# A change to a kernel

A Trainium2 kernel in raw Bass for eight cores. Each change is traced through the code before it is run; then its result is given, and at the end why.

## The inputs

From the reference program:

~~~python
kernel_name = 'mk_seq_preln_d1_jaxref_r2_bf8abe'
_drawn_inputs = setup_inputs
def setup_inputs(seed: int=0):
    np.random.seed(seed)
    _w = jnp.asarray
    def _L0_attn_setup():
        import jax, jax.numpy as jnp
        import numpy as np
        import math
        B, T, E, H = (4, 1024, 512, 16)
        D = E // H
        rng = jax.random.key(seed)
        k1, k2, k3, k4, k5 = jax.random.split(rng, 5)
        scale_w = 1.0 / math.sqrt(E)
        return {'query': jax.random.normal(k1, (B, T, E), jnp.float32), 'key': jax.random.normal(k2, (B, T, E), jnp.float32), 'value': jax.random.normal(k3, (B, T, E), jnp.float32), 'in_proj_weight': jax.random.normal(k4, (3 * E, E), jnp.float32) * scale_w, 'out_proj_weight': jax.random.normal(k5, (E, E), jnp.float32) * scale_w}
    _L0_attn_in = _L0_attn_setup()
    def _L0_ffn_setup():
        import jax, jax.numpy as jnp
        import numpy as np
        from jax import lax
        T, B, I, M, O = (128, 64, 512, 512, 512)
        def _xavier(key, shape):
            fan_out, fan_in = shape
            limit = float(np.sqrt(6.0 / (fan_in + fan_out)))
            return jax.random.uniform(key, shape, jnp.float32, -limit, limit)
        key = jax.random.key(seed)
        ks = jax.random.split(key, 9)
        x = jax.random.normal(ks[0], (T, B, I), jnp.float32)
        return {'x': x, 'wf': _xavier(ks[1], (M, I)), 'uf': _xavier(ks[2], (M, M)), 'bf': jnp.zeros((M,), jnp.float32), 'wi': _xavier(ks[3], (M, I)), 'ui': _xavier(ks[4], (M, M)), 'bi': jnp.zeros((M,), jnp.float32), 'wc': _xavier(ks[5], (M, I)), 'uc': _xavier(ks[6], (M, M)), 'bc': jnp.zeros((M,), jnp.float32), 'wo': _xavier(ks[7], (O, I)), 'uo': _xavier(ks[8], (O, M)), 'bo': jnp.zeros((O,), jnp.float32), 'in_c': jnp.zeros((M,), jnp.float32)}
    _L0_ffn_in = _L0_ffn_setup()
    _d = {'L0_attn_query': _L0_attn_in['query'], 'L0_attn_key': _L0_attn_in['key'], 'L0_attn_value': _L0_attn_in['value'], 'L0_attn_in_proj_weight': _L0_attn_in['in_proj_weight'], 'L0_attn_out_proj_weight': _L0_attn_in['out_proj_weight'], 'L0_ffn_wf': _L0_ffn_in['wf'], 'L0_ffn_uf': _L0_ffn_in['uf'], 'L0_ffn_bf': _L0_ffn_in['bf'], 'L0_ffn_wi': _L0_ffn_in['wi'], 'L0_ffn_ui': _L0_ffn_in['ui'], 'L0_ffn_bi': _L0_ffn_in['bi'], 'L0_ffn_wc': _L0_ffn_in['wc'], 'L0_ffn_uc': _L0_ffn_in['uc'], 'L0_ffn_bc': _L0_ffn_in['bc'], 'L0_ffn_wo': _L0_ffn_in['wo'], 'L0_ffn_uo': _L0_ffn_in['uo'], 'L0_ffn_bo': _L0_ffn_in['bo'], 'L0_ffn_in_c': _L0_ffn_in['in_c']}
    _x0 = _d['L0_attn_query']
    _d['L0_attn_query'] = jax.random.normal(jax.random.fold_in(jax.random.key(seed), 1), (8, 1024, 512), dtype=_x0.dtype)
    del _x0
    return _d
def setup_inputs(seed=0):
    import zlib
    import numpy as np
    out = dict(_drawn_inputs(seed))
    spreads = {'L0_ffn_bf': (0.0, 0.795),
     'L0_ffn_bi': (0.0, 0.713),
     'L0_ffn_bc': (0.0, 0.1),
     'L0_ffn_bo': (0.0, 0.1),
     'L0_ffn_in_c': (0.0, 0.8)}
    factors = {}
    for name, (base, spread) in spreads.items():
        noise = np.random.default_rng([zlib.crc32(name.encode()), seed]).standard_normal(out[name].shape)
        drawn = base * np.exp(spread * noise) if base else spread * noise
        out[name] = jnp.asarray(drawn.astype(out[name].dtype))
    for name, factor in factors.items():
        out[name] = (out[name] * factor).astype(out[name].dtype)
    return out
~~~

## The kernel

This version passes the check below. Parts that the changes do not touch are left out, as marked.

~~~python
from contextlib import ExitStack
import numpy as np
import concourse.bass as bass
from concourse import mybir
ALU = mybir.AluOpType
ACT = mybir.ActivationFunctionType
AX_X = mybir.AxisListType.X
F32 = mybir.dt.float32
F16 = mybir.dt.float16
BF16 = mybir.dt.bfloat16
U32 = mybir.dt.uint32
CORES = 8
P = 128
B, T, E = 8, 1024, 512
H, D = 16, 32
NQ = T // CORES
TT = T // P
OWN = NQ // TT
EC = E // P
HG = P // D
NG = H // HG
GROUPS = B * NG
UNITS = TT
HALF = T // 2
HL = 2
PASSES = ((0, 0), (0, 1), (1, 0))
MAX_PIECES = (("early", 0), ("early", 2), ("late", 0), ("early", 1), ("early", 3), ("late", 1))
# ... lines 28 to 30 left out
VW = 2 * D + 1
GATES = 3
LN_EPS = 1e-5
EXPONENT = 0x7F800000
W_TOP = 4.0
FF_TOP = 4096.0
# ... lines 37 to 42 stand in the diff
FF_ORDER = ("wo", "wf", "wi", "uf", "ui", "wc", "uc", "uo")
FF = len(FF_ORDER)
OF_STATE = [int(name[0] == "u") for name in FF_ORDER]
PIECES = FF * EC
STACK_DMAS = 3 * HG
# ... lines 48 to 55 left out
KEYS_AT = {0: ((0, 0), (0, 1)), 1: ((1, 0),), 2: ((1, 1),)}
# ... lines 57 to 73 left out
def normalisation():
# ... lines 75 to 77 left out
    for b in range(2, B):
# ... lines 79 to 84 left out
        put(later + MOMENTS_IN_AT, "moments_in", b)
        for e, first in enumerate(chunks):
            put(start + (LOAD_FIRST_AT[e] if e < 2 else chunks[e - 2] + LOAD_AFTER), "load_chunk", b, e)
# ... lines 88 to 90 left out
def timeline():
    steps = []
    def add(*step):
        steps.append(step)
    def keys(n, half):
        for part in range(2):
            add("keys", n, half, part)
# ... lines 98 to 105 left out
    def first_tiles(half, *stages):
        for t in range(half * TT // 2, (half + 1) * TT // 2):
# ... lines 108 to 121 left out
    keys(0, 0)
# ... lines 123 to 127 left out
    add("keys_low", 0, 0)
    first_tiles(1, "first_turn", "first_copy")
    add("fill_ones", 0)
    keys(0, 1)
# ... lines 132 to 137 stand in the diff
    for pair in range(TT // 2):
        add("token_stats", 1, pair)
    add("token_moments", 1)
    add("queries_low", 0)
    add("moments_in", 1)
    add("masks")
    add("second_loads")
    keys(1, 0)
    keys(1, 1)
    add("weight_tops", 3)
    add("weight_split", 3)
    add("keys_low", 1, 0)
    add("fill_probabilities")
    for t in range(TT):
# ... lines 152 to 155 left out
        second_batch(t - TT)
        for part in range(2):
            add("values_in", 0, t, part)
        if t == TT - 1:
# ... lines 160 to 165 stand in the diff
            add("max_chunk", 0, 2 * (t - 2))
            add("max_chunk", 0, 2 * (t - 2) + 1)
    add("values_low", 0, TT - 1)
    later = normalisation()
    tops, splits, lows = list(range(PIECES)), list(range(PIECES)), []
# ... lines 171 to 181 stand in the diff
                second_batch(u)
# ... lines 183 to 195 stand in the diff
                if (g, u) == (0, 7):
# ... lines 197 to 204 stand in the diff
                add("queries_low", b + 1)
            for stage, at in TAIL.items():
                if b and (g, u) == at:
                    add(stage, b - 1)
# ... lines 209 to 214 left out
            if u == 7 and n + 1 < GROUPS:
# ... lines 216 to 228 left out
            for step in ENDING.get((GROUPS - n, u), ()):
                add(*step)
    for u in range(UNITS - LAG, UNITS):
        add("values", GROUPS - 1, u)
    add("heads_copy", GROUPS - 1)
# ... lines 234 to 267 left out
def work_uses():
    uses = {}
    for stage, *at in TIMELINE:
        if stage in ("first_turn", "queries", "max_rows", "heads_turn", "project_out", "ln2_turn", "output_x", "output_c",
                     "piece_reduce", "piece_scale") or \
                stage in ("keys", "values_in") and at[-1] == 1:
            key = (stage, *(at[:-1] if stage in ("keys", "values_in") else at))
            uses[key] = len(uses)
    return uses
USE = work_uses()
FILLED_BY = list(USE)
def build(nc, a):
    with ExitStack() as ctx:
        ctx.enter_context(nc.allow_non_contiguous_dma(reason="means and scales of 8 tokens a partition"))
        def sb(name, shape, dt):
            return ctx.enter_context(nc.sbuf_tensor(name, shape, dt))
        def sem(name):
            return ctx.enter_context(nc.semaphore(name))
        def slots(name, count=2):
            return [sem(f"{name}{s}") for s in range(count)]
        def scratch(name, shape, dt):
            return nc.dram_tensor(name, shape, dt, kind="Internal").ap()
        moments_dram = scratch("moments_dram", (B, 2, T), F32)
        x1_dram = scratch("x1_dram", (B, P, E), F32)
        x2_dram = scratch("x2_dram", (B, P, HL * EC * NQ), F16)
        ff_dram = scratch("ff_dram", (FF, P, HL, EC, E), F16)
        w_in = sb("w_in", [P, HL * EC * 3 * E], F16)
        w_o1 = sb("w_o1", [P, HL, EC, E], F16)
        xn = sb("xn", [P, 2 * HL * EC * T], F16)
        ks = sb("ks", [P, K_SLOTS * HG * T], F16)
# ... lines 298 to 304 stand in the diff
        xs = sb("xs", [P, 2 * 2 * E], F32)
        piece = sb("piece", [P, 2 * E], F32)
        piece_parts = sb("piece_parts", [P, 2, HL, E], F16)
        p32 = sb("p32", [P, 2, HG, NQ], F32)
        mask_q = sb("mask_q", [P, T], BF16)
        mask_t = sb("mask_t", [P, HG, OWN], BF16)
        ident16 = sb("ident16", [P, P], F16)
# ... lines 312 to 318 stand in the diff
        l_inv = sb("l_inv", [P, H], F32)
# ... lines 320 to 326 stand in the diff
        token_moments = sb("token_moments", [P, 2, TT], F32)
        power = sb("power", [P, TT], F32)
        stats2 = sb("stats2", [P, 6], F32)
        mean_var2 = sb("mean_var2", [P, 2], F32)
# ... lines 331 to 334 left out
        exp_scale, y_scale = sb("exp_scale", [P, 1], F32), sb("y_scale", [P, 1], F32)
# ... lines 336 to 342 left out
        gate_bias = sb("gate_bias", [P, GATES, EC], F32)
        c_start = sb("c_start", [P, EC], F32)
        w_in_v = w_in[:, :].rearrange("p (l e f) -> p l e f", l=HL, e=EC)
        xn_v = xn[:, :].rearrange("p (s l e t) -> p s l e t", s=2, l=HL, e=EC)
# ... lines 347 to 353 stand in the diff
        piece_v = piece[:, :].rearrange("p (s e) -> p s e", s=2)
        v_half = TT * H * VW
        w_raw = [v[:, v_half + i * 2 * EC * E:v_half + (i + 1) * 2 * EC * E].bitcast(F32) for i in range(2)] + \
                [ks[:, 2 * HG * T:2 * HG * T + 2 * EC * E].bitcast(F32)]
# ... lines 358 to 360 left out
        first_parts = v[:, 0:TT * HL * E].rearrange("p (t l e) -> p t l e", t=TT, l=HL)
        xt_second = v[:, v_half + 2 * EC * E:v_half + 2 * EC * E + 2 * 2 * T].bitcast(F32).rearrange("p (e t) -> p e t", e=2)
        w_parts = [w_in_v[:, :, :, E:2 * E], w_in_v[:, :, :, 0:E], w_in_v[:, :, :, 2 * E:3 * E], w_o1[:, :, :, :]]
        matrix = HL * EC * E
        w_gates = [xn[:, g * matrix:(g + 1) * matrix].rearrange("p (l e f) -> p l e f", l=HL, e=EC) for g in range(GATES)]
        u_out2 = xn[:, GATES * matrix:(GATES + 1) * matrix].rearrange("p (l e f) -> p l e f", l=HL, e=EC)
        w_out2 = moments[:, :].bitcast(F16).rearrange("p (l e f) -> p l e f", l=HL, e=EC)
        u_gates = [w_in_v[:, :, :, i * E:(i + 1) * E] for i in (0, 2, 1)]
        x2 = v[:, 0:B * HL * EC * NQ].rearrange("p (b l e q) -> p b l e q", b=B, l=HL, e=EC)
        zx_slots = [ks[:, slot * HG * T:slot * HG * T + B * E].bitcast(F32).rearrange("p (b e) -> p b e", b=B // 2)
# ... lines 371 to 377 stand in the diff
        bo_row, state = piece[:, 0:E], piece[:, E:2 * E]
        pre = xt[:, 0:2 * E].rearrange("p (s e) -> p s e", s=2)
        h_out = xt[:, 2 * E:4 * E].rearrange("p (s e) -> p s e", s=2)
        ps = ctx.enter_context(nc.psum_tensor("ps", [P, 8, E], F32))
        made, mask_loaded, masks_made, misc_loaded = sem("made"), sem("mask_loaded"), sem("masks_made"), sem("misc_loaded")
        own = sem("own")
        xs_first_loaded, xt_first_loaded = slots("xs_first_loaded", TT // 2), slots("xt_first_loaded", EC)
        first_normed, first_high, first_low, first_turned = sem("first_normed"), sem("first_high"), slots("first_low"), slots("first_turned")
        xs_loaded, stats_done, var_done, eps_added = slots("xs_loaded"), sem("stats_done"), sem("var_done"), sem("eps_added")
        moments_done, moments_stored, moments_loaded = sem("moments_done"), sem("moments_stored"), sem("moments_loaded")
        xt_loaded, centered, scaled = slots("xt_loaded"), sem("centered"), sem("scaled")
        xn_high, xn_done = sem("xn_high"), sem("xn_done")
        w_loaded, w_top, w_all, w_scaled = slots("w_loaded", 4), sem("w_top"), sem("w_all"), sem("w_scaled")
        w_turned, w_row = sem("w_turned"), sem("w_row")
        w_in_place, w_high, w_done = sem("w_in_place"), sem("w_high"), sem("w_done")
        work_ready = sem("work_ready")
        k_high, k_done, k_stacked = sem("k_high"), sem("k_done"), sem("k_stacked")
        q_high, q_done, q_stacked = sem("q_high"), sem("q_done"), sem("q_stacked")
        v_high, v_done = sem("v_high"), sem("v_done")
        max_ready, max_read, max_split, max_in = sem("max_ready"), sem("max_read"), sem("max_split"), sem("max_in")
        scores_ready, exp_done, p_done, values_done = sem("scores_ready"), sem("exp_done"), sem("p_done"), sem("values_done")
        heads_copied, heads_normed = sem("heads_copied"), sem("heads_normed")
        parts_high, parts_done, turned_done = sem("parts_high"), sem("parts_done"), sem("turned_done")
        own_loaded, x1_done, x1_stored = sem("own_loaded"), sem("x1_done"), sem("x1_stored")
        var2_done, eps2_added, rstd2_done, x2_normed, x2_stored = sem("var2_done"), sem("eps2_added"), sem("rstd2_done"), sem("x2_normed"), sem("x2_stored")
        piece_loaded, piece_topped = slots("piece_loaded"), sem("piece_topped")
        ff_topped, ff_rowed, ff_scaled = sem("ff_topped"), sem("ff_rowed"), sem("ff_scaled")
        piece_high, piece_done, piece_stored = sem("piece_high"), sem("piece_done"), slots("piece_stored")
        w_gates_loaded, u_gates_loaded = slots("w_gates_loaded", GATES), slots("u_gates_loaded", GATES)
        w_out_loaded, u_out_loaded = sem("w_out_loaded"), sem("u_out_loaded")
        x2_loaded, x1_loaded = slots("x2_loaded", B), sem("x1_loaded")
        bo_loaded = sem("bo_loaded")
        z_ready, gates_done, c_done, zx_done = sem("z_ready"), sem("gates_done"), sem("c_done"), sem("zx_done")
        state_done, pre_done, h_done = sem("state_done"), sem("pre_done"), sem("h_done")
        out_done, out_stored = slots("out_done"), sem("out_stored")
        def bank_of(use):
            return WORK + use % WORK_BANKS
        def work(use):
            return ps[:, bank_of(use), :]
# ... lines 417 to 426 left out
        def turned_tile(t):
            return work(USE["first_turn", t]).bitcast(F16).rearrange("p (l e t) -> p l e t", l=HL, e=EC)
# ... lines 429 to 436 left out
        def _(sp):
# ... lines 438 to 448 left out
            def load_chunk(b, e):
# ... lines 450 to 460 left out
            def first_loads():
# ... lines 462 to 470 left out
                load_chunk(1, 0)
                load_chunk(1, 1)
# ... lines 473 to 481 left out
            def second_loads():
                sp.wait_ge(w_done, 2)
                load_chunk(1, 2)
                load_chunk(1, 3)
# ... lines 486 to 495 left out
            def moments_in(b):
                sp.wait_ge(moments_stored, 16 * b)
                if b > 1:
# ... lines 499 to 507 stand in the diff
                elif n == K_SLOTS - 1:
# ... lines 509 to 515 stand in the diff
                if b >= 2:
                    sp.wait_ge(scores_ready, unit_index((b - 1) * NG, 0))
                for r, l in enumerate((0, 1, 0)):
                    for h in range(HG):
                        sp.dma_start(qs[r * D:(r + 1) * D, b % 2, :, h], qstage[h * D:(h + 1) * D, l]
# ... lines 521 to 527 left out
            def piece_low(i):
                sp.wait_ge(piece_done, i + 1)
                sp.dma_start(ff_dram[i // EC, :, :, i % EC, :], piece_parts[:, i % 2]).then_inc(piece_stored[i % 2], 16)
                if PIECES + i + 2 < 2 * PIECES:
# ... lines 532 to 539 stand in the diff
            def ln2_turn(b):
                sp.wait_ge(turned_done, 2 * b + 2)
                sp.dma_start(x2_dram[b], turned[:, :, :, :].rearrange("p l e q -> p (l e q)")).then_inc(x2_stored, 16)
            def load_ff(part):
# ... lines 544 to 548 left out
                if part == 0:
                    sp.wait_ge(scaled, chunk_index(B, 0))
                    load("wo", w_out2, w_out_loaded)
                    sp.wait_ge(work_ready, USE["keys", (B - 1) * NG - 1, 1] + 1)
                    sp.wait_ge(work_ready, USE["values_in", B - 2, TT - 1] + 1)
                    load("wf", w_gates[0], w_gates_loaded[0])
                    load("wi", w_gates[1], w_gates_loaded[1])
                    sp.wait_ge(work_ready, USE["queries", B - 1] + 1)
                    load("uf", u_gates[0], u_gates_loaded[0])
                if part == 1:
                    sp.wait_ge(work_ready, USE["values_in", B - 1, TT - 1] + 1)
                    load("ui", u_gates[1], u_gates_loaded[1])
                if part == 2:
                    sp.wait_ge(work_ready, USE["keys", GROUPS - 1, 1] + 1)
# ... lines 563 to 567 left out
            def load_x2(b):
                sp.wait_ge(values_done, values_until(GROUPS - NG))
                sp.wait_ge(x2_stored, 16 * (b + 1))
                sp.dma_start(x2[:, b].rearrange("p l e q -> p (l e q)"), x2_dram[b]).then_inc(x2_loaded[b], 16)
                if b == B - 1:
                    sp.wait_ge(values_done, values_until(GROUPS))
                    sp.wait_ge(x1_stored, 16 * B)
                    sp.dma_start(x1_all, x1_dram.rearrange("b p e -> p b e")).then_inc(x1_loaded, 16)
            def output(b):
                sp.wait_ge(out_done[b % 2], b // 2 + 1)
# ... lines 578 to 584 stand in the diff
            sp.wait_ge(out_stored, 16 * B)
        @block.tensor
        def _(pe):
            def take(use):
# ... lines 589 to 593 left out
                if stage == "keys":
                    pe.wait_ge(k_done, 2 * at[0] + at[1] + 1)
# ... lines 596 to 603 left out
                if stage == "project_out":
                    pe.wait_ge(x1_done, at[0] + 1)
# ... lines 606 to 613 left out
            def weight_tops(r):
# ... lines 615 to 617 left out
                for i in range(first, last):
                    turned_top = nc.tensor.matmul(ps[0:1, PVB, (i - first) * P:(i - first + 1) * P], tops16[:, i:i + 1], identb[:, :],
# ... lines 620 to 622 left out
                nc.tensor.matmul(ps[:, PVB, SPREAD + first:SPREAD + last], ones_row[:, :], row_top[:, first:last],
                                 start=True, stop=True, skip_group_check=True).then_inc(w_all, 1)
            def piece_reduce():
                use = USE["piece_reduce",]
                take(use)
                pe.wait_ge(ff_topped, 1)
                nc.tensor.matmul(work(use)[0:1, 0:P], ff_top16[:, :], identb[:, :], start=True, stop=True).then_inc(work_ready, 1)
            def piece_scale():
                use = USE["piece_scale",]
                take(use)
                pe.wait_ge(ff_rowed, 1)
                nc.tensor.matmul(work(use)[:, 0:1], ones_row[:, :], ff_row[:, :], start=True, stop=True).then_inc(work_ready, 1)
# ... lines 635 to 642 left out
            def turn_parts(use, part):
                bank = work(use).bitcast(F16)
                for l in range(HL):
                    for e in range(EC):
                        at = (l * EC + e) * P
                        last = nc.tensor.transpose(bank[:, at:at + P], part(l, e), ident16[:, :])
# ... lines 649 to 655 left out
            def first_turn(t):
                use = USE["first_turn", t]
# ... lines 658 to 661 left out
            def queries(b):
                use = USE["queries", b]
# ... lines 664 to 666 left out
                for m in range(NG):
                    last = three_pass(work(use)[:, m * NQ:(m + 1) * NQ].rearrange("p (t q) -> p t q", t=TT),
# ... lines 669 to 672 left out
            def keys(n, half, part):
                b, m = divmod(n, NG)
                use = USE["keys", n, half]
                if part == 0:
                    take(use)
                    pe.wait_ge(w_done, 1)
                xn_until(b, 2 * part + 1, (half + 1) * TT // 2)
                last = three_pass(work(use), lambda l, e: w_in_v[:, l, e, E + m * P:E + (m + 1) * P],
                                  lambda l, e: xn_v[:, b % 2, l, e, half * HALF:(half + 1) * HALF],
                                  part == 0, part == 1, range(2 * part, 2 * part + 2))
                if part == 1:
                    last.then_inc(work_ready, 1)
            def values_in(b, t, part):
                use = USE["values_in", b, t]
                if part == 0:
                    take(use)
                    pe.wait_ge(w_done, 3)
                xn_until(b, 2 * part + 1)
                last = three_pass(work(use), lambda l, e: xn_v[:, b % 2, l, e, t * P:(t + 1) * P],
                                  lambda l, e: w_in_v[:, l, e, 2 * E:3 * E],
                                  part == 0, part == 1, range(2 * part, 2 * part + 2))
                if part == 1:
                    last.then_inc(work_ready, 1)
            def max_chunk(n, k):
                b, g = divmod(n, NG)
                part, h = MAX_PIECES[k]
                count = n * NMAX + k
                if k == 0:
                    pe.wait_ge(k_stacked, 16 * STACK_DMAS * (n + 1))
                    pe.wait_ge(q_stacked, 16 * STACK_DMAS * (b + 1))
                if count >= 2:
                    pe.wait_ge(max_read, count - 1)
                if part == "early":
                    nc.tensor.matmul(ps[:, MAXB + count % 2, :], qs[0:3 * D, b % 2, g, h, :],
                                     ks_v[0:3 * D, n % K_SLOTS, h, 0:HALF], start=True, stop=True).then_inc(max_ready, 1)
                    return
                for first, head in ((P // 2, h), (0, h + 2)):
                    last = nc.tensor.matmul(ps[first:first + P // 2, MAXB + count % 2, :], qs[0:3 * D, b % 2, g, head, LATE],
                                            ks_v[0:3 * D, n % K_SLOTS, head, HALF:T], start=True, stop=True,
                                            tile_position=(0, first), skip_group_check=True)
                last.then_inc(max_ready, 1)
            def max_rows(n):
                use = USE["max_rows", n]
# ... lines 716 to 719 left out
                for h in range(HG):
                    last = nc.tensor.matmul(work(use)[:, h * NQ:(h + 1) * NQ], mparts[:, h, :], ident16[:, :],
                                            start=h == 0, stop=h == HG - 1, skip_group_check=True)
                last.then_inc(work_ready, 1)
            def scores(n, u):
# ... lines 725 to 730 left out
                if n < K_SLOTS and u == 0:
# ... lines 732 to 734 left out
                bank = ps[:, SCB + count % 2, :].rearrange("p (h q) -> p h q", h=HG)
                for h in range(HG):
                    nc.tensor.matmul(bank[:, h, 0:NQ - u * OWN], ks_v[:, n % K_SLOTS, h, u * P:(u + 1) * P],
                                     qs[:, b % 2, g, h, u * OWN:NQ], start=h == 0, stop=False, skip_group_check=True)
                nc.tensor.matmul(bank[:, :, 0:OWN], identb[:, :], mask_t[:, :, :], start=False, stop=True,
                                 skip_group_check=True).then_inc(scores_ready, 1)
            def values(n, u):
# ... lines 742 to 749 left out
                bank = ps[:, PVB, 0:HG * VW].rearrange("p (h d) -> p h d", h=HG)
                for h in range(HG):
                    for l in range(HL):
                        last = nc.tensor.matmul(bank[:, h], pt_v[:, u, l, h, :], v_v[:, b % 2, u, g * HG + h, :],
                                                start=(u, h, l) == (0, 0, 0),
                                                stop=(u, h, l) == (UNITS - 1, HG - 1, HL - 1), skip_group_check=True)
# ... lines 756 to 773 left out
            def gate_x(t, m):
                if t == 0:
                    if MAXB + m < SCB:
                        pe.wait_ge(max_read, GROUPS * NMAX)
                    else:
                        pe.wait_ge(exp_done, GROUPS * UNITS)
# ... lines 780 to 805 left out
            def output_c():
# ... lines 807 to 809 left out
                for e in range(EC):
                    pe.wait_ge(c_done, EC * B + e + 1)
                    last = three_pass(work(use), lambda l, e: c_parts[:, B % 2, l, e, :], lambda l, e: u_out2[:, l, e, :],
                                      True, True, (e,))
                last.then_inc(work_ready, 1)
            run({"first_turn": first_turn, "queries": queries, "keys": keys, "values_in": values_in, "max_chunk": max_chunk,
# ... lines 816 to 820 left out
        def _(act):
            def filled(use):
                act.wait_ge(work_ready, use + 1)
            def weight_split(r):
                act.wait_ge(w_scaled, r + 1)
                for i in range(ROUNDS[r][0], min(ROUNDS[r][1], 4)):
                    if by_gpsimd(i):
                        nc.scalar.activation(w_raw[i], w_raw[i], ACT.Copy, scale=scale[:, i:i + 1]).then_inc(w_in_place, 1)
                        act.wait_ge(w_in_place, i)
                        nc.scalar.activation(w_parts[i][:, 0], w_raw[i], ACT.Copy).then_inc(w_high, 1)
                    else:
                        nc.scalar.activation(w_parts[i][:, 0], w_raw[i], ACT.Copy, scale=scale[:, i:i + 1]
                                             ).then_inc(w_high, 1)
            def masks():
                act.wait_ge(misc_loaded, 32)
                for g in range(GATES):
                    nc.scalar.activation(gate_bias[:, g], bias[:, g], ACT.Copy, scale=SIGMOID_HALF[g])
                act.wait_ge(mask_loaded, 32)
                nc.scalar.activation(mask_t[:, :, :], p32[:, 1, :, 0:OWN], ACT.Copy).then_inc(masks_made, 1)
                nc.scalar.activation(mask_q[:, :], piece[:, :], ACT.Copy).then_inc(masks_made, 1)
            def first_high_(t):
                act.wait_ge(first_normed, t + 1)
                nc.scalar.activation(first_parts[:, t, 0], xs_first[:, t], ACT.Copy).then_inc(first_high, 1)
            def first_copy(t):
                if t % 2:
                    return
                filled(USE["first_turn", t])
                nc.scalar.activation(xn_v[:, 0, :, :, t * P:(t + 1) * P], turned_tile(t), ACT.Copy).then_inc(first_turned[0], 1)
            def chunk_high(b, e):
                k = chunk_index(b, e)
                act.wait_ge(scaled, k + 1)
                if b >= 2 and e == 0:
                    act.wait_ge(work_ready, USE["keys", (b - 1) * NG - 1, 1] + 1)
                nc.scalar.activation(xn_v[:, b % 2, 0, e], chunk_at(b, e), ACT.Copy).then_inc(xn_high, 1)
            def queries(b):
                filled(USE["queries", b])
                if b:
                    act.wait_ge(q_stacked, 16 * STACK_DMAS * b)
                nc.scalar.activation(qstage[:, 0], work(USE["queries", b]).rearrange("p (m q) -> p m q", m=NG),
                                     ACT.Copy).then_inc(q_high, 1)
            def keys(n, half, part):
                if part == 0:
# ... lines 863 to 871 stand in the diff
                    return
                use = USE["values_in", b, t]
                filled(use)
                if b >= 2 and t == 0:
# ... lines 876 to 878 left out
                nc.scalar.activation(v_v[:, b % 2, t, :, 0:D], work(use).rearrange("p (h d) -> p h d", h=H), ACT.Copy
                                     ).then_inc(v_high, 1)
            def max_rows(n):
                b, g = divmod(n, NG)
                use = USE["max_rows", n]
                filled(use)
                nc.scalar.activation(qs[3 * D:P, b % 2, g], work(use)[3 * D:P, :].rearrange("p (h q) -> p h q", h=HG),
                                     ACT.Copy).then_inc(max_in, 1)
            def scores(n, u):
                count = unit_index(n, u)
                columns = NQ - u * OWN
                bank = ps[:, SCB + count % 2, :].rearrange("p (h q) -> p h q", h=HG)[:, :, 0:columns]
# ... lines 891 to 896 left out
                nc.scalar.activation(pt_v[:, u, 0, :, u * OWN:NQ], bank, ACT.Exp, scale=exp_scale[:, 0:1])
                if count >= 2:
                    act.wait_ge(p_done, count - 1)
                nc.scalar.activation(p32[:, count % 2, :, 0:columns], bank, ACT.Exp, scale=exp_scale[:, 0:1]
                                     ).then_inc(exp_done, 1)
            def heads_copy(n):
# ... lines 903 to 906 left out
                nc.scalar.activation(o_raw[:, g * HG:(g + 1) * HG],
                                     ps[:, PVB, 0:HG * VW].rearrange("p (h d) -> p h d", h=HG), ACT.Copy
                                     ).then_inc(heads_copied, 1)
            def split(count):
                if count > 1:
                    act.wait_ge(turned_done, count - 1)
                nc.scalar.activation(parts[:, 0], normed[:, :], ACT.Copy).then_inc(parts_high, 1)
# ... lines 914 to 916 left out
            def ln2_high(b):
                act.wait_ge(x2_normed, b + 1)
                split(2 * b + 2)
            def turn(use):
                filled(use)
                nc.scalar.activation(turned[:, :, :, :].rearrange("p l e q -> p (l e q)"), work(use).bitcast(F16), ACT.Copy
# ... lines 923 to 927 left out
            def ln2_turn(b):
                act.wait_ge(x1_done, b + 1)
# ... lines 930 to 948 left out
            def output_x_copy(b):
                use = USE["output_x", b]
                filled(use)
                if b % (B // 2) == 0:
                    act.wait_ge(scores_ready, unit_index(GROUPS - 2 + b // (B // 2), 0))
                nc.scalar.activation(zx[b], work(use), ACT.Copy).then_inc(zx_done, 1)
# ... lines 955 to 965 left out
        def _(pool):
# ... lines 967 to 980 left out
            def shift_rows(slot):
# ... lines 982 to 986 left out
                nc.gpsimd.memset(ks_v[3 * D:P, slot], SHIFT_ROW).then_inc(made, 1)
# ... lines 988 to 991 left out
            def fill_ones(b):
                if b == 0:
                    pool.wait_ge(work_ready, USE["first_turn", TT - 1] + 1)
# ... lines 995 to 997 left out
                nc.gpsimd.memset(v_v[:, b, :, :, 2 * D:VW], 1.0).then_inc(made, 1)
            def first_moments(half):
                some = slice(half * TT // 2, (half + 1) * TT // 2)
                pool.wait_ge(var_done, half + 1)
                pool.wait_ge(made, MADE_FIRST)
                nc.gpsimd.tensor_tensor(var_eps[:, some], token_moments[:, 1, some], eps[:, some], ALU.add).then_inc(eps_added, 1)
                pool.wait_ge(eps_added, half + 1)
# ... lines 1005 to 1056 left out
        def _(dve):
# ... lines 1058 to 1083 left out
            def first_moments(half):
                dve.wait_ge(stats_done, (half + 1) * TT // 2)
                moments_of(half * TT // 2, (half + 1) * TT // 2)
            def first_normalise(t):
                dve.wait_ge(moments_done, t // (TT // 2) + 1)
                nc.vector.tensor_scalar(xs_first[:, t], xs_first[:, t], token_moments[:, 0, t:t + 1], token_moments[:, 1, t:t + 1],
                                        ALU.subtract, ALU.mult).then_inc(first_normed, 1)
# ... lines 1091 to 1098 left out
            def weight_tops(r):
# ... lines 1100 to 1111 left out
                nc.vector.tensor_reduce(row_top[:, first:last], ps[0:1, PVB, 0:(last - first) * P].rearrange("o (i p) -> o i p", p=P),
                                        AX_X, ALU.max).then_inc(w_row, 1)
            def weight_split(r):
# ... lines 1115 to 1117 left out
                spread = ps[:, PVB, SPREAD:SPREAD + 5]
                after(nc.vector.tensor_scalar(inv[:, some], spread[:, some], 1.0 / W_TOP, None, ALU.mult))
# ... lines 1120 to 1124 left out
                if r == 1:
                    after(nc.vector.scalar_tensor_tensor(exp_scale[:, :], inv[:, 0:1], D ** -0.5, inv[:, 1:2],
                                                         ALU.mult, ALU.mult))
                if last == 5:
                    after(nc.vector.tensor_tensor(y_scale[:, :], inv[:, 2:3], inv[:, 3:4], ALU.mult))
            def weight_low(i):
# ... lines 1131 to 1133 left out
                nc.vector.scalar_tensor_tensor(w_parts[i][:, 1], w_raw[i], scale[:, i:i + 1], w_parts[i][:, 0],
                                               ALU.mult, ALU.subtract).then_inc(w_done, 1)
# ... lines 1136 to 1141 left out
            def scale_chunk(b, e):
# ... lines 1143 to 1146 left out
                nc.vector.tensor_tensor(chunk_at(b, e), chunk_at(b, e), moments_v[:, 1], ALU.mult).then_inc(scaled, 1)
# ... lines 1148 to 1154 left out
            def queries_low(b):
                dve.wait_ge(q_high, b + 1)
                nc.vector.tensor_tensor(qstage[:, 1], work(USE["queries", b]).rearrange("p (m q) -> p m q", m=NG),
                                        qstage[:, 0], ALU.subtract).then_inc(q_done, 1)
# ... lines 1159 to 1165 stand in the diff
                nc.vector.tensor_tensor(v_v[:, b % 2, t, :, D:2 * D],
                                        work(USE["values_in", b, t]).rearrange("p (h d) -> p h d", h=H),
                                        v_v[:, b % 2, t, :, 0:D], ALU.subtract).then_inc(v_done, 1)
            def max_chunk(n, k):
                part, h = MAX_PIECES[k]
                half = int(part == "late")
                count = n * NMAX + k
# ... lines 1173 to 1181 stand in the diff
                dve.wait_ge(max_read, (n + 1) * NMAX)
                after(nc.vector.tensor_copy(mx[LATE, 1, 2:4], mx[0:P // 2, 1, 0:2]))
                after(nc.vector.tensor_tensor(mx[LATE, 0], mx[LATE, 0], mx[LATE, 1], ALU.max))
                if n:
                    dve.wait_ge(work_ready, USE["max_rows", n - 1] + 1)
                else:
                    dve.wait_ge(made, MADE_FIRST)
                after(nc.vector.tensor_scalar(mparts[:, :, 3 * D], mx[:, 0], -1.0 / SHIFT_ROW, None, ALU.mult))
                nc.vector.scalar_tensor_tensor(mparts[:, :, 3 * D + 1], mx[:, 0], -1.0 / SHIFT_ROW, mparts[:, :, 3 * D],
                                               ALU.mult, ALU.subtract).then_inc(max_split, 1)
            def heads_norm(b):
# ... lines 1193 to 1196 left out
                after(nc.vector.reciprocal(l_inv[:, :], o_raw[:, :, 2 * D]))
                after(nc.vector.tensor_tensor(by_head, o_raw[:, :, 0:D], o_raw[:, :, D:2 * D], ALU.add))
                nc.vector.tensor_tensor(by_head, by_head, l_inv[:, :].unsqueeze(2).broadcast_to([P, H, D]), ALU.mult
# ... lines 1200 to 1204 left out
                split(2 * b + 1)
            def ln2_low(b):
                split(2 * b + 2)
            def add_own(b):
# ... lines 1209 to 1218 stand in the diff
                after(nc.vector.bn_stats(stats2[:, :], x1[:, :]))
                nc.vector.bn_aggr(mean_var2[:, :], stats2[:, :]).then_inc(var2_done, 1)
            def ln2_apply(b):
                dve.wait_ge(rstd2_done, b + 1)
                dve.wait_ge(parts_done, 2 * b + 1)
                nc.vector.tensor_scalar(normed[:, :], x1[:, :], mean_var2[:, 0:1], rstd2[:, 0:1], ALU.subtract, ALU.mult
                                        ).then_inc(x2_normed, 1)
# ... lines 1226 to 1231 left out
            def piece_reduce():
                dve.wait_ge(piece_topped, PIECES)
                after(nc.vector.tensor_scalar(piece_tops[:, 1], piece_tops[:, 1], inv[:, 4:5], None, ALU.mult))
# ... lines 1235 to 1237 left out
                use = USE["piece_reduce",]
                filled(use)
                nc.vector.tensor_reduce(ff_row[:, :], work(use)[0:1, 0:P], AX_X, ALU.max).then_inc(ff_rowed, 1)
            def piece_scale():
                use = USE["piece_scale",]
                filled(use)
                after(nc.vector.tensor_scalar(ff_inv[:, :], work(use)[:, 0:1], 1.0 / FF_TOP, None, ALU.mult))
                for g in range(GATES):
                    after(nc.vector.tensor_scalar(gate_scale[:, g:g + 1], ff_inv[:, :], SIGMOID_HALF[g], None, ALU.mult))
                after(nc.vector.reciprocal(ff_scale[:, 0:1], ff_inv[:, :]))
                nc.vector.tensor_tensor(ff_scale[:, 1:2], ff_scale[:, 0:1], inv[:, 4:5], ALU.mult).then_inc(ff_scaled, 1)
                dve.wait_ge(ff_scaled, 1)
            def piece_low(i):
# ... lines 1251 to 1253 left out
                nc.vector.scalar_tensor_tensor(piece_parts[:, i % 2, 1], piece_v[:, k % 2], ff_scale[:, which:which + 1],
                                               piece_parts[:, i % 2, 0], ALU.mult, ALU.subtract).then_inc(piece_done, 1)
            def state_parts(m, slot):
                after(nc.vector.tensor_scalar(c_parts[:, slot, 0, m], c[:, m], scale[:, 4:5], None, ALU.mult))
                nc.vector.scalar_tensor_tensor(c_parts[:, slot, 1, m], c[:, m], scale[:, 4:5], c_parts[:, slot, 0, m],
                                               ALU.mult, ALU.subtract).then_inc(c_done, 1)
            def state_start():
                dve.wait_ge(k_stacked, 16 * STACK_DMAS * GROUPS)
                for m in range(EC):
                    after(nc.vector.tensor_copy(c[:, m], c_start[:, m:m + 1].broadcast_to([P, NQ])))
                    state_parts(m, 0)
            def gate_c(t, m):
                count = t * EC + m
                dve.wait_ge(gates_done, count + 1)
                forget, take_in, cell = (gates[:, count % 2, g] for g in range(GATES))
                after(nc.vector.scalar_tensor_tensor(fc, forget, 1.0, c[:, m], ALU.add, ALU.mult))
                after(nc.vector.scalar_tensor_tensor(ig, take_in, 1.0, cell, ALU.add, ALU.mult))
                after(nc.vector.tensor_tensor(total, fc, ig, ALU.add))
                after(nc.vector.tensor_scalar(c[:, m], total, 0.5, None, ALU.mult))
                state_parts(m, (t + 1) % 2)
            def output_c():
                use = USE["output_c",]
                filled(use)
                dve.wait_ge(bo_loaded, 16)
                nc.vector.scalar_tensor_tensor(state, work(use), ff_inv[:, 0:1], bo_row, ALU.mult, ALU.add
# ... lines 1279 to 1284 left out
            def output(b):
# ... lines 1286 to 1288 left out
                nc.vector.scalar_tensor_tensor(pre[:, b % 2], zx[b], ff_inv[:, 0:1], state, ALU.mult, ALU.add
# ... lines 1290 to 1294 left out
            run({"first_moments": first_moments, "first_normalise": first_normalise, "first_low": first_low_,
                 "first_copy": first_copy, "token_stats": token_stats, "token_moments": token_moments_,
                 "weight_tops": weight_tops, "weight_split": weight_split, "weight_low": weight_low, "center": center,
                 "scale": scale_chunk, "remainder": remainder, "queries_low": queries_low, "keys_low": keys_low,
# ... lines 1299 to 1303 left out
def masks(core):
# ... lines 1305 to 1309 left out
    mask_q[:, HALF:] = mask_q[late, HALF:]
    mask_t = np.where(tile[:, None] > own[None, :], MASKED, 0.0).astype(np.float32)
    return order, mask_q, np.repeat(mask_t[:, None, :], HG, axis=1)
def kernel(L0_attn_query, L0_attn_key, L0_attn_value, L0_attn_in_proj_weight, L0_attn_out_proj_weight, L0_ffn_wf,
# ... lines 1314 to 1318 left out
    w_q, w_k, w_v = np.asarray(L0_attn_in_proj_weight).reshape(3, E, E)
# ... lines 1320 to 1348 left out
~~~

## The check

Each version is built for the chip and then run in the instruction-level simulator with its race detector on. The run must end, and the outputs must be finite and agree with the reference within bounds. A version can fail by a data race, a semaphore race, a deadlock, NaN or inf, wrong values, a read of memory that it has not written, or a refusal by the build. The simulator fills memory that was never written with NaN and refuses most reads of bytes that still belong to an earlier tile. The race detector takes semaphore waits and drains, with what follows from them, as order. Queue order serves between TensorE's matmuls and transposes, except in the row-tile case below; on another engine it does not order a compute instruction's write after an earlier compute instruction's read, whatever the distance. It also counts as data races, when nothing orders them, two engines on one PSUM bank and 32-partition quadrant, reads included; two matmuls from different row tiles of one tiling mode into one bank and quadrant; and two Pool instructions in which different Q7 cores both read or both write the same 16 partitions, the cores being counted from each operand's start partition. A wait on an engine's compute instruction covers its earlier compute instructions. Most reads of SBUF or PSUM bytes last written under another tensor's name are refused, padding included.

## Change 1, to the kernel above

~~~diff
--- before.py
+++ after.py
@@ -37,6 +37,7 @@
 SHIFT_ROW = 32768.0
 MASKED = -3.0e38
 K_SLOTS = 3
+K_AHEAD = 3
 LAG = 3
 WORK, MAXB, SCB, PVB = 0, 3, 5, 7
 WORK_BANKS = MAXB - WORK
@@ -132,6 +133,7 @@
     add("weight_tops", 2)
     add("weight_split", 2)
     add("keys_low", 0, 1)
+    add("keys_stack", 0)
     add("queries", 0)
     add("weight_low", 2)
     add("shift_rows", 2)
@@ -160,6 +162,11 @@
             add("max_rows", 0)
         if t == 0:
             add("keys_low", 1, 1)
+            add("keys_stack", 1)
+        if t in (4, 6):
+            keys(2, t // 2 - 2)
+        if t in (5, 7):
+            add("keys_low", 2, t // 2 - 2)
         if t == 3:
             add("weight_low", 3)
         if 2 <= t <= 4:
@@ -171,11 +178,13 @@
     for n in range(GROUPS):
         b, g = divmod(n, NG)
         for u in range(UNITS):
-            if u or n + 2 >= GROUPS:
+            if u or n + K_AHEAD >= GROUPS:
                 add("scores", n, u)
             else:
-                add("keys", n + 2, *KEYS_AT[0][0])
+                add("keys", n + K_AHEAD, *KEYS_AT[0][0])
                 add("scores", n, u)
+            if u == 0 and n + 2 < GROUPS:
+                add("keys_stack", n + 2)
             if u == 6 and n + 1 < GROUPS:
                 add("max_parts", n + 1)
             if n == 0:
@@ -183,13 +192,11 @@
             for step in later.get(unit_index(n, u), ()):
                 add(*step)
             maxima = [("max_chunk", n + 1, k) for k in MAX_AT.get(u, ())] if n + 1 < GROUPS else []
-            if (n, u) == (GROUPS - 3, 3):
-                add("keys_low", GROUPS - 1, 1)
             for step in maxima[:1]:
                 add(*step)
-            if n + 2 < GROUPS:
+            if n + K_AHEAD < GROUPS:
                 for half, part in KEYS_AT.get(u, ())[0 if u else 1:]:
-                    add("keys", n + 2, half, part)
+                    add("keys", n + K_AHEAD, half, part)
             if b + 1 < B:
                 for k, part in VALUES_AT.get(u, ()):
                     add("values_in", b + 1, 2 * g + k, part)
@@ -197,8 +204,8 @@
                     add("queries", b + 1)
             for step in maxima[1:]:
                 add(*step)
-            if u in (1, 3) and n + 2 < GROUPS and (n, u) != (GROUPS - 3, 3):
-                add("keys_low", n + 2, u // 2)
+            if u in (1, 3) and n + K_AHEAD < GROUPS:
+                add("keys_low", n + K_AHEAD, u // 2)
             if u in (5, 7) and b + 1 < B:
                 add("values_low", b + 1, 2 * g + u // 6)
             if (g, u) == (1, 0) and b + 1 < B:
@@ -298,7 +305,7 @@
         qs = sb("qs", [P, 2, NG, HG, NQ], F16)
         v = sb("v", [P, 2 * TT * H * VW], F16)
         pt = sb("pt", [P, TT * HL * HG * NQ], F16)
-        kstage = sb("kstage", [P, HL * T], F16)
+        kstage = sb("kstage", [P, 2 * HL * T], F16)
         qstage = sb("qstage", [P, HL, NG, NQ], F16)
         xt = sb("xt", [P, 2 * T], F32)
         moments = sb("moments", [P, 2 * T], F32)
@@ -312,7 +319,6 @@
         identb = sb("identb", [P, P], BF16)
         ones_row = sb("ones_row", [1, P], BF16)
         warm = sb("warm", [P, 1], F32)
-        unmaxed = sb("unmaxed", [P, 2, HALF], BF16)
         mx = sb("mx", [P, 2, HG], F32)
         mparts = sb("mparts", [P, HG, P], F16)
         o_raw = sb("o_raw", [P, H, VW], F32)
@@ -320,7 +326,6 @@
         normed = sb("normed", [P, E], F32)
         parts = sb("parts", [P, HL, E], F16)
         turned = sb("turned", [P, HL, EC, NQ], F16)
-        x_own = sb("x_own", [P, E], F32)
         x1 = sb("x1", [P, E], F32)
         stats = sb("stats", [P, TT, 6], F32)
         eps, var_eps = sb("eps", [P, TT], F32), sb("var_eps", [P, TT], F32)
@@ -347,7 +352,7 @@
         ks_v = ks[:, :].rearrange("p (s h t) -> p s h t", s=K_SLOTS, h=HG)
         v_v = v[:, :].rearrange("p (s t h d) -> p s t h d", s=2, t=TT, h=H)
         pt_v = pt[:, :].rearrange("p (t l h q) -> p t l h q", t=TT, l=HL, h=HG)
-        kstage_v = kstage[:, :].rearrange("p (l t) -> p l t", l=HL)
+        kstage_v = kstage[:, :].rearrange("p (s l t) -> p s l t", s=2, l=HL)
         xt_v = xt[:, :].rearrange("p (s t) -> p s t", s=2)
         moments_v = moments[:, :].rearrange("p (r t) -> p r t", r=2)
         xs_v = xs[:, :].rearrange("p (s k e) -> p s k e", s=2, k=2)
@@ -371,7 +376,7 @@
                     for slot in ((GROUPS - 3) % K_SLOTS, (GROUPS - 2) % K_SLOTS)]
         zx = [zx_slots[b // (B // 2)][:, b % (B // 2)] for b in range(B)]
         x1_all = pt[:, 0:2 * B * E].bitcast(F32).rearrange("p (b e) -> p b e", b=B)
-        c_parts = kstage[:, :].rearrange("p (s l e q) -> p s l e q", s=2, l=HL, e=EC)
+        c_parts = kstage[:, 0:HL * T].rearrange("p (s l e q) -> p s l e q", s=2, l=HL, e=EC)
         gates = xs[:, 0:2 * GATES * NQ].rearrange("p (s g q) -> p s g q", s=2, g=GATES)
         fc, ig, total = (xs[:, (2 * GATES + i) * NQ:(2 * GATES + i + 1) * NQ] for i in range(3))
         c = xs[:, (2 * GATES + 3) * NQ:(2 * GATES + 3 + EC) * NQ].rearrange("p (e q) -> p e q", e=EC)
@@ -499,9 +504,7 @@
                     sp.wait_ge(scaled, chunk_index(b, 0))
                 sp.dma_start(moments_v[:, :, :].rearrange("p r t -> p (r t)"),
                              moments_dram[b].rearrange("r t -> (r t)").partition_broadcast(P)).then_inc(moments_loaded, 16)
-            def keys_low(n, half):
-                if half == 0:
-                    return
+            def keys_stack(n):
                 sp.wait_ge(k_done, 2 * n + 2)
                 if n >= K_SLOTS:
                     sp.wait_ge(scores_ready, unit_index(n - K_SLOTS + 1, 0))
@@ -509,7 +512,7 @@
                     sp.wait_ge(w_done, 3)
                 for h in range(HG):
                     for r, l in enumerate((0, 0, 1)):
-                        sp.dma_start(ks_v[r * D:(r + 1) * D, n % K_SLOTS, h], kstage_v[h * D:(h + 1) * D, l]
+                        sp.dma_start(ks_v[r * D:(r + 1) * D, n % K_SLOTS, h], kstage_v[h * D:(h + 1) * D, n % 2, l]
                                      ).then_inc(k_stacked, 16)
             def queries_low(b):
                 sp.wait_ge(q_done, b + 1)
@@ -532,8 +535,9 @@
                     load_piece(PIECES + i + 2)
             def heads_norm(b):
                 if b:
-                    sp.wait_ge(x1_done, b)
-                sp.dma_start(x_own[:, :], a["x_own"][b]).then_inc(own_loaded, 16)
+                    sp.wait_ge(x1_stored, 16 * b)
+                    sp.wait_ge(x2_normed, b)
+                sp.dma_start(x1[:, :], a["x_own"][b]).then_inc(own_loaded, 16)
             def add_own(b):
                 sp.wait_ge(x1_done, b + 1)
                 sp.dma_start(x1_dram[b], x1[:, :]).then_inc(x1_stored, 16)
@@ -578,7 +582,7 @@
                 sp.dma_start(a["out"][b], x1_all[:, b]).then_inc(out_stored, 16)
             run({"first_loads": first_loads, "first_low": first_low_, "weight_low": weight_low,
                  "second_loads": second_loads, "token_stats": token_stats, "token_moments": moments_out,
-                 "moments_in": moments_in, "load_chunk": load_chunk, "keys_low": keys_low,
+                 "moments_in": moments_in, "load_chunk": load_chunk, "keys_stack": keys_stack,
                  "queries_low": queries_low, "masks": masks, "piece_top": piece_top, "piece_low": piece_low,
                  "heads_norm": heads_norm, "add_own": add_own,
                  "ln2_turn": ln2_turn, "load_ff": load_ff, "load_x2": load_x2, "output": output})
@@ -863,9 +867,9 @@
                     return
                 use = USE["keys", n, half]
                 filled(use)
-                if n and half == 0:
-                    act.wait_ge(k_stacked, 16 * STACK_DMAS * n)
-                nc.scalar.activation(kstage_v[:, 0, half * HALF:(half + 1) * HALF], work(use), ACT.Copy
+                if n >= 2 and half == 0:
+                    act.wait_ge(k_stacked, 16 * STACK_DMAS * (n - 1))
+                nc.scalar.activation(kstage_v[:, n % 2, 0, half * HALF:(half + 1) * HALF], work(use), ACT.Copy
                                      ).then_inc(k_high, 1)
             def values_in(b, t, part):
                 if part == 0:
@@ -1159,7 +1163,7 @@
             def keys_low(n, half):
                 cols = slice(half * HALF, (half + 1) * HALF)
                 dve.wait_ge(k_high, 2 * n + half + 1)
-                nc.vector.tensor_tensor(kstage_v[:, 1, cols], work(USE["keys", n, half]), kstage_v[:, 0, cols],
+                nc.vector.tensor_tensor(kstage_v[:, n % 2, 1, cols], work(USE["keys", n, half]), kstage_v[:, n % 2, 0, cols],
                                         ALU.subtract).then_inc(k_done, 1)
             def values_low(b, t):
                 dve.wait_ge(v_high, b * TT + t + 1)
@@ -1173,9 +1177,8 @@
                 if count == 0:
                     dve.wait_ge(masks_made, 2)
                 dve.wait_ge(max_ready, count + 1)
-                if count >= 2:
-                    dve.wait_ge(max_read, count - 1)
-                nc.vector.tensor_tensor_reduce(unmaxed[:, count % 2], ps[:, MAXB + count % 2, :],
+                bank = ps[:, MAXB + count % 2, :]
+                nc.vector.tensor_tensor_reduce(bank, bank,
                                                mask_q[:, half * HALF:(half + 1) * HALF], 1.0, MASKED, ALU.add, ALU.max,
                                                mx[:, half, h:h + 1]).then_inc(max_read, 1)
             def max_parts(n):
@@ -1209,10 +1212,7 @@
                 use = USE["project_out", b]
                 filled(use)
                 dve.wait_ge(own_loaded, 16 * (b + 1))
-                if b:
-                    dve.wait_ge(x1_stored, 16 * b)
-                    dve.wait_ge(x2_normed, b)
-                nc.vector.scalar_tensor_tensor(x1[:, :], work(use), y_scale[:, 0:1], x_own[:, :], ALU.mult, ALU.add
+                nc.vector.scalar_tensor_tensor(x1[:, :], work(use), y_scale[:, 0:1], x1[:, :], ALU.mult, ALU.add
                                                ).then_inc(x1_done, 1)
             def ln2_stats(b):
                 dve.wait_ge(x1_done, b + 1)
~~~

### Trace

1. The diff in order.
 - `K_AHEAD = 3` is added; `K_SLOTS` stays 3.
 - `keys_stack` becomes its own step: 0 after `keys_low(0,1)`, 1 at t=0, n+2 at unit 0 of group n.
 - keys of group 2 move into the `values_in(0, t)` loop (t=4..7); later keys run three groups ahead.
 - The last-group exception for `keys_low` goes, and its condition uses `K_AHEAD`.
 - `kstage` doubles to two slots indexed n % 2; `c_parts` takes the first half.
 - `unmaxed` and `x_own` are removed.
 - SP's `keys_low` becomes `keys_stack`, with the same `k_stacked` semaphore.
 - SP's `heads_norm` loads into `x1` behind `x1_stored` and `x2_normed`.
 - ACT's `keys` waits `k_stacked` for n-1 groups instead of n; DVE's `keys_low` uses the slot.
 - `max_chunk` writes its elementwise result back to its PSUM bank.
 - `add_own` reads and writes `x1`.

2. Space per partition. `kstage` grows from 2·1024·2 = 4096 B to 8192 B. `unmaxed` frees 2·512·2 = 2048 B and `x_own` frees 512·4 = 2048 B. The net is 0 bytes, so the total is unchanged.

3. Are the work banks free of a cycle in the new prologue? The uses run vi3, vi4, k(2,0), vi5, vi6, k(2,1), vi7, max_rows(0), k(3,0). With three banks, k(2,1) waits for k(2,0), whose `keys_low` is at t=5, before t=6. k(3,0) waits for k(2,1), whose `keys_low` is at t=7. The tile `values_low` steps lie in hidden lines, but the three-use distance leaves vi6 behind vi4 and vi7 behind vi5. No cycle shows in the printed lines.

4. Is `xn` ready for keys one group earlier? keys(4b) now stand in group 4b-3. `values_in(b, 0)` stands in group 4b-4 and already takes all four chunks of that batch over all tiles. The normalisation must therefore precede the moved keys. The other direction: `chunk_high(b, 0)` waits for the last keys of batch b-2, which now come earlier. Both directions close.

5. PSUM output of the max reduction. Input and output are F32 in the same bank, the mask is SBUF BF16, and only one tensor input is from PSUM. The Trainium skill's PSUM page allows a 4-byte VectorE write there. PE reuses bank count % 2 after `max_wait` on `max_read` count-1, which covers the DVE instruction that both read and wrote it. The next matmul has `start=True`, so the leftover data is overwritten. The removed DVE wait protected only `unmaxed`. The maxima in `mx` are still gathered behind `max_read` (n+1)·NMAX. In step wording, `max_wait` is the PE line `pe.wait_ge(max_read, count - 1)`.

6. `x1` loaded in place. For b=1 SP waits `x1_stored` 16, so the earlier store has read `x1`, and `x2_normed` 1, so DVE's normalise is finished and its earlier stats reads with it. DVE then waits `own_loaded` 32 before the add. `ln2_apply(0)` precedes the wait's need. This closes for b=7 too, with 112 and 7.

7. Slot lifetimes of `ks`. Stack n+2 writes slot (n+2) % 3 = (n-1) % 3 and waits `scores_ready` 8n, the completion of all scores of group n-1. For n=2 the retained `w_done` 3 covers the raw weight in slot 2. For 31 the wait is `scores_ready` 232, and the slot is 1. The target slots are free.

8. Now the count of `k_stacked`. A stack is `STACK_DMAS * HG`-like bookkeeping: the loops issue 4·3 = 12 DMAs of 16, so 192 per group, and `STACK_DMAS` = 3·HG = 12 agrees. Before, ACT's keys(1,0) waited for 192; `k_done` 3 and 4 follow from it, and stack 1 waits `k_done` 4. So stack 1 could not be issued before stack 0 had landed, and a total of 192 named stack 0 exactly.

9. What orders stack 1 now? `if n >= 2 and half == 0` leaves keys(1,0) with no wait. Stack 0 waits `k_done` 2. Stack 1 waits `k_done` 4, which comes from DVE after `k_high` 4, from ACT after `work_ready`. None of these reads `k_stacked`. On SP the steps between them are loads and stores whose printed waits are `w_done`, `moments_stored`, `q_done` and `k_done`. None of the printed waits names `k_stacked`.

10. Which waits fall in that window? ACT's keys(2,0) at t=4 waits `k_stacked` 16·12·1 = 192, meaning stack 0. PE's `max_chunk(0,0)` at t=2 waits the same 192 for stack 0. Stack 1, at t=0 in the timeline, can already be adding to the same semaphore. Unless something orders stack 1 after stack 0, increments from stack 1 can supply what stack 0 still owes. Does one queue save it? The Trainium skill's DMA page says completion is not FIFO per issuing engine, and that two DMAs in flight on one semaphore let a wait pass before the earlier one has landed. So queue order alone does not close it.

11. What happens if it passes early? ACT writes `kstage_v[:, 0, 0, ...]` while a DMA of stack 0 may still read it, and PE may read unstacked rows of `ks` slot 0. Those are data hazards arising from the same ambiguous wait.

12. A middle trip, n=8. Stack 10 waits `k_done` 22 and `scores_ready` 64. `k_done` 22 rests on ACT's keys(10,0), which waited 192·9: stacks 0 to 8. `scores_ready` 64 lies behind `max_chunk(8,0)`, which waited 192·9 as well. Stack 9 is not covered by either. Then keys(11,0) and `max_chunk(9,0)` wait 192·10, for stack 9, while stack 10 may be incrementing. The same pattern of waits repeats from group to group.

13. The last trip. `state_start` waits 192·32, the full total, which only all increments reach; that one is unambiguous. keys(31,0) waits 192·30 while stack 30 can be in flight.

14. Weighing. Space, work banks, PSUM in-place output, `x1` reuse and `ks` slots close. The fault is the single `k_stacked` semaphore after the second staging slot removed the ordering between consecutive stacks. It is met first in the prologue, at the waits for 192. The forecast is a semaphore race report; a data race on `kstage` or `ks` is the less likely name for the same fault.

Verdict before the run: it fails with a semaphore race (chance of passing: 7 in 100).

### Result

The version failed with a semaphore race.

~~~text
SemaphoreRace: PE (I-1583) waits for semaphore $148 k_stacked >= 384, which can be met by SP (I-118) (incremented it to 208), SP (I-119) (incremented it to 224), SP (I-120) (incremented it to 240), SP (I-121) (incremented it to 256), SP (I-122) (incremented it to 272), SP (I-123) (incremented it to 288), SP (I-124) (incremented it to 304), SP (I-125) (incremented it to 320), SP (I-126) (incremented it to 336), SP (I-127) (incremented it to 352), SP (I-128) (incremented it to 368), SP (I-129) (incremented it to 384) and also by SP (I-120) (incremented it to 240), SP (I-121) (incremented it to 256), SP (I-122) (incremented it to 272), SP (I-123) (incremented it to 288), SP (I-124) (incremented it to 304), SP (I-125) (incremented it to 320), SP (I-126) (incremented it to 336), SP (I-127) (incremented it to 352), SP (I-128) (incremented it to 368), SP (I-129) (incremented it to 384), SP (I-1
~~~

## Trying a fix

Step 12 of the trace found this fault. PE I-1583 waiting for 384 is `max_chunk(1, 0)`, SP I-118 to I-129 are stack 1 (208 to 384), and the alternative set, cut off in the message, lacks I-118 and I-119, so stack 2 likely fills in. One SP wait per stack orders all waits.

~~~diff
--- before.py
+++ after.py
@@ -506,4 +506,6 @@
                              moments_dram[b].rearrange("r t -> (r t)").partition_broadcast(P)).then_inc(moments_loaded, 16)
             def keys_stack(n):
+                if n:
+                    sp.wait_ge(k_stacked, 16 * STACK_DMAS * n)
                 sp.wait_ge(k_done, 2 * n + 2)
                 if n >= K_SLOTS:
~~~

Stack n now issues only after all 192·n earlier counts have arrived, so its increments follow those counted by the waits of PE and ACT for earlier stacks. The awaited DMAs are already issued and need nothing further from SP, so no cycle arises. Space and the two staging slots stay as they are. The risk left is a second fault hidden by this one, in the moved keys or in the loads into `x1`. Chance of passing: 84 in 100.

The patched version passed the check.

The run confirms that ordering the stacks clears the report; the patched version was not run on a chip. It does not show which DMAs fill the second list. The patch removes the race but adds more order than needed: no two stacks overlap in flight, and SP holds its later loads and stores while it waits. One count per staging slot, `n % 2`, at SP, PE, ACT and `state_start` would be another place to mend. The longer key lead and both staging slots stay.

## Why change 1 failed

The deciding rule is in the Trainium skill's DMA page: completion is not FIFO per issuing engine, and a later DMA's increments can fill an earlier one's count. Such an increment is safe only when it is ordered after the wait, or after the increments that the wait counted. Before the change, ACT's wait for n full groups before half 0 supplied that order, since stack n follows `k_done` of its own keys. A chip could read unlanded rows of `ks`, or overwrite `kstage` under a DMA (not run).

The trace in hindsight. The forecast of the trace was right. Step 9 decided it, by following `if n >= 2 and half == 0` to consecutive stacks that ACT's waits no longer order. Step 12's pattern, shifted to n = 0, gives the reported case.

The message does not bear out step 14's "met first in the prologue, at the waits for 192": the reported wait is for 384. PE's wait for 192 of step 10 comes before its wait for 384 and was not reported; step 9's window between stacks 0 and 1 crosses left-out SP lines.

The data hazards of step 11 follow from the same fault, and none is reported for the patched version. Its pass also supports steps 2 to 7 on space, banks, the in-place maxima, `x1` and the `ks` slots, in the simulator.

To carry over. When a second staging slot relaxes the wait between successive DMA batches that count on one semaphore, check at every wait on it whether the next batch can already be in flight. Where it can, see whether each slot has its own count, or whether the issuing engine waits for the previous batch first.
